# A change to a kernel

A Trainium2 kernel in raw Bass. Each change is traced through the code before it is run; then its result is given, and at the end why.

## The inputs

From the reference program:

~~~python
kernel_name = 'mk_xattn_seq_d1_seqx_r2_3ba68d'
~~~

The reference program's inputs, by name, type and shape:

~~~text
x: float32 [2, 2048, 512]
ctx_1024: float32 [2, 154, 512]
mask_BxS2_ik0: int32 [2, 154]
L0_xattn_ln0_w: float32 [512]
L0_xattn_ln0_b: float32 [512]
L0_xattn_qkv_w: float32 [1536, 512]
L0_xattn_sa_proj_w: float32 [512, 512]
L0_xattn_ln1_w: float32 [512]
L0_xattn_ln1_b: float32 [512]
L0_xattn_q_w: float32 [512, 512]
L0_xattn_k_w: float32 [512, 512]
L0_xattn_v_w: float32 [512, 512]
L0_xattn_ca_proj_w: float32 [512, 512]
L0_xattn_ln2_w: float32 [512]
L0_xattn_ln2_b: float32 [512]
L0_xattn_fc1_w: float32 [2048, 512]
L0_xattn_fc1_b: float32 [2048]
L0_xattn_fc2_w: float32 [512, 2048]
L0_xattn_fc2_b: float32 [512]
~~~

## The kernel

This version passes the check below. Parts that the changes do not touch are left out, as marked.

~~~python
import math
from contextlib import ExitStack
import concourse.bass as bass
from concourse import mybir
P = 128
ALU = mybir.AluOpType
ACT = mybir.ActivationFunctionType
F32 = mybir.dt.float32
F32R = mybir.dt.float32r
I32 = mybir.dt.int32
AX_X = mybir.AxisListType.X
HEAD_DIM = 32
HEADS_PER_GROUP = P // HEAD_DIM
TOK = 512
SUB = TOK // P
# ... lines 16 to 24 left out
    def sbuf(self, name, shape, dtype=F32):
        return self.stack.enter_context(self.nc.sbuf_tensor(f"{self.phase}_{name}", shape, dtype))
    def psum(self, name, shape):
        return self.stack.enter_context(self.nc.psum_tensor(f"{self.phase}_{name}", shape, F32))
    def sem(self, name):
        self.sems.append(self.nc.alloc_semaphore(f"{self.phase}_{name}"))
        return self.sems[-1]
# ... lines 32 to 435 left out
    second = first = 0
# ... lines 437 to 489 left out
def attention_phase(nc, name, q_t, k_t, v, out, keys, tiles_per_stage, mask_rows=None):
# ... lines 491 to 496 left out
    stages_per_group = tokens // batches // span
    groups = batches * groups_per_batch
    stages = groups * stages_per_group
    heads = HEADS_PER_GROUP
    scale = 1.0 / math.sqrt(HEAD_DIM)
    masked = mask_rows is not None
    base = 3 * HEAD_DIM
    score_rows = base + (2 if masked else 0)
    exp_rows = score_rows + 2
    long = keys >= TOK
    n_k = -(-keys // P)
# ... lines 508 to 518 left out
    ring = 3 if long else 2
    n_items = len(items)
    per_head = n_items // heads
# ... lines 522 to 524 left out
    p_slots = 8 if long else 4
# ... lines 526 to 530 left out
    n_sums = len(sum_ends)
# ... lines 532 to 546 left out
        at = 2 * sum_ends[p][1] + sum_lag
# ... lines 548 to 556 left out
    at = schedule.index(("first", n_parts - 1, 1))
# ... lines 558 to 564 left out
        at, (what, n, of) = schedule.index(after), job
# ... lines 566 to 573 left out
        last_sum = [job for job in schedule if job[0] == "add_up" and job[1] == (r + 1) * sums_per_tile - 1][0]
        of = last_sum[2]
# ... lines 576 to 589 left out
        what, number, of = job
# ... lines 591 to 600 left out
            if what == "second" and number == heads * (steps - n_k + tiles[-1]) + heads - 1:
                traffic.append((n, "k", j, of))
            if what == "weigh" and number == steps - n_k + tiles[-1]:
# ... lines 604 to 606 left out
    with ExitStack() as stack:
        m = Memory(nc, stack, name)
        k_move = m.sbuf("k_move", [P, heads, keys], F32R)
        k_hold = m.sbuf("k_hold", [P, heads, keys], F32R)
        q_hold = m.sbuf("q_hold", [P, heads, span], F32R)
        q_move = m.sbuf("q_move", [P, 2, heads, span], F32R)
        v_sb = m.sbuf("v_sb", [P, n_k, P])
        expo = m.sbuf("expo", [P, p_slots, heads, TOK])
        pair_sum = m.sbuf("pair_sum", [P, pair_slots, heads, TOK])
# ... lines 616 to 619 left out
        max_high = m.sbuf("max_high", [n_max, P], F32R)
        max_low = m.sbuf("max_low", [n_max, P], F32R)
# ... lines 622 to 625 left out
        first = m.psum("first", [P, ring, TOK])
        second = m.psum("second", [P, ring, TOK])
# ... lines 628 to 632 left out
        k_move_loaded = [m.sem(f"k_move_loaded{h}") for h in range(len(head_sets))]
        k_hold_loaded = [m.sem(f"k_hold_loaded{j}") for j in range(len(sets))]
        v_loaded = [m.sem(f"v_loaded{j}") for j in range(len(sets))]
        q_hold_loaded = [m.sem(f"q_hold_loaded{h}") for h in range(len(head_sets))]
        q_move_loaded = m.sem("q_move_loaded")
        max_loaded = m.sem("max_loaded")
        first_done = m.sem("first_done")
        first_read = m.sem("first_read")
# ... lines 641 to 643 left out
        second_done = m.sem("second_done")
# ... lines 645 to 647 left out
        total_done = m.sem("total_done")
# ... lines 649 to 651 left out
        mean_done = m.sem("mean_done")
        out_stored = [m.sem(f"out_stored{u}") for u in range(2)]
        waits_passed = m.sem("waits_passed")
        def ge(eng, sem, value, alone=False):
            if isinstance(value, int) and value <= 0:
                return
            if alone and not isinstance(value, int):
                wait_alone(eng, sem, value, waits_passed)
            else:
                eng.wait_ge(sem, value)
        k_count = 16 * (3 + masked)
        n_constants = 2 + masked
        with nc.Block() as block:
            @block.sync
            def _(sp):
                def stacked(dst, src, parts, rows, cols, sem):
                    for j, part in enumerate(parts):
                        sp.dma_start(dst[j * HEAD_DIM:(j + 1) * HEAD_DIM].bitcast(F32),
                                     src[part, rows, cols].rearrange("(a d) t -> d a t", d=HEAD_DIM)).then_inc(sem, 16)
                def group_of(g):
                    return g // groups_per_batch, g % groups_per_batch
                def mask_of(b, n_heads, k0, n):
                    return mask_rows[b, :, k0:k0 + n].unsqueeze(1).to_broadcast([2, n_heads, n])
                def load_k_move(g, h):
                    b, group = group_of(g)
                    a, n = head_sets[h][0], len(head_sets[h])
                    stacked(k_move[:, a:a + n], k_t, (0, 0, 1), bass.ds(group * P + a * HEAD_DIM, n * HEAD_DIM),
                            bass.ds(b * keys, keys), k_move_loaded[h])
                    if masked:
                        sp.dma_start(k_move[base:base + 2, a:a + n].bitcast(F32), mask_of(b, n, 0, keys)).then_inc(
                            k_move_loaded[h], 16)
                def load_k_hold(g, j):
                    b, group = group_of(g)
                    k0, n = sets[j][0] * width, len(sets[j]) * width
                    stacked(k_hold[:, :, k0:k0 + n], k_t, (0, 0, 1), bass.ds(group * P, P),
                            bass.ds(b * keys + k0, n), k_hold_loaded[j])
                    if masked:
                        sp.dma_start(k_hold[base:base + 2, :, k0:k0 + n].bitcast(F32), mask_of(b, heads, k0, n)).then_inc(
                            k_hold_loaded[j], 16)
# ... lines 691 to 696 left out
                def query_slice(i, r=0, n=span):
                    b, group = group_of(i // stages_per_group)
                    return group, bass.ds(b * (tokens // batches) + (i % stages_per_group) * span + r * TOK, n)
                def load_q_hold(i, h):
                    group, cols = query_slice(i)
                    a, n = head_sets[h][0], len(head_sets[h])
                    stacked(q_hold[:, a:a + n], q_t, (0, 1, 0), bass.ds(group * P + a * HEAD_DIM, n * HEAD_DIM), cols,
                            q_hold_loaded[h])
                def load_q_move(i):
                    group, cols = query_slice(i)
                    stacked(q_move[:, i % 2], q_t, (0, 1, 0), bass.ds(group * P, P), cols, q_move_loaded)
                def load_max(i):
                    ge(sp, first_read, n_reads * (i + 1), alone=True)
                    for row, src in ((score_rows, max_high), (score_rows + 1, max_low)):
                        sp.dma_start(q_move[row:row + 1, i % 2].rearrange("o a (s t) -> o (a s) t", t=P).bitcast(F32),
                                     src[:].bitcast(F32)).then_inc(max_loaded, 16)
                def store_out(i, r):
                    n = i * r_tiles + r
                    ge(sp, mean_done, n + 1, alone=True)
                    group, cols = query_slice(i, r, TOK)
                    sp.dma_start(out[bass.ds(group * P, P), cols], mean[:, r % n_acc]).then_inc(out_stored[r % n_acc], 16)
                def stage(i, g, qt):
# ... lines 719 to 721 left out
                    new_next = (qt + 1) % stages_per_group == 0 and not last
                    new_after = (qt + 2) % stages_per_group == 0 and not last2
                    after = (i + 2) // stages_per_group if isinstance(i, int) or stages_per_group == 1 else g + 1
# ... lines 725 to 754 left out
                for h in range(len(head_sets)):
# ... lines 756 to 758 left out
                    sp.wait_ge(first_done, per_head * (head_sets[h][-1] + 1))
# ... lines 760 to 775 left out
                for u in range(n_acc):
                    sp.wait_ge(out_stored[u], 16 * stages * r_tiles // n_acc)
            @block.gpsimd
            def _(pool):
                make_identity(nc, pool, identity, ident_done)
                pool.wait_ge(ident_done, 2)
                nc.gpsimd.memset(k_hold[base:base + 4].bitcast(F32), -1.0).then_inc(second_constants, 1)
                for u in range(2):
                    pool.wait_ge(second_constants, u + 1)
                    nc.gpsimd.memset(q_move[base:base + 4, u].bitcast(F32), 1.0).then_inc(second_constants, 1)
                pool.wait_ge(second_constants, 3)
                def add_pairs(i):
                    for n, (what, p) in enumerate(pool_ops):
                        if what == "pair":
# ... lines 790 to 794 left out
                            nc.gpsimd.tensor_tensor(pair_sum[0:width, p % pair_slots], expo[0:width, t % p_slots],
                                                    expo[0:width, (t + 1) % p_slots], ALU.add).then_inc(pool_done, 1)
                        else:
                            a, b = sum_ends[p]
                            ge(pool, pool_done, len(pool_ops) * i + n)
                            nc.gpsimd.tensor_tensor(pair_sum[0:width, a % pair_slots], pair_sum[0:width, a % pair_slots],
                                                    pair_sum[0:width, b % pair_slots], ALU.add).then_inc(pool_done, 1)
# ... lines 802 to 805 left out
            def _(pe):
                def first_pass(i, part):
                    n, half = part // parts, part % parts
                    a, s, k0 = items[n]
# ... lines 810 to 824 left out
                    if half == parts - 1:
                        mm.then_inc(first_done, 1)
                def turn_max(i):
                    ge(pe, row_max_done, i + 1)
                    nc.tensor.transpose(first[0:n_turned, 0, 0:P], row_max[:], identity[:]).then_inc(turned, 1)
                def second_pass(i, n):
                    t, a = n // heads, n % heads
                    r, k = t // n_k, t % n_k
                    if a == 0 and r == 0:
                        for j, tiles in enumerate(sets):
                            if k == tiles[0]:
                                ge(pe, k_hold_loaded[j], k_count * (i // stages_per_group + 1))
                    if n == 0:
                        ge(pe, q_move_loaded, 48 * (i + 1))
                        ge(pe, max_loaded, 32 * (i + 1))
                    held = n - ring if n >= ring else (heads * steps - 1 - n) // ring * ring + n - heads * steps
                    ge(pe, exp_done, heads * steps * i + held + 1)
                    nc.tensor.matmul(second[0:width, n % ring], k_hold[0:exp_rows, a, k * width:(k + 1) * width],
                                     q_move[0:exp_rows, i % 2, a, r * TOK:(r + 1) * TOK],
                                     start=True, stop=True).then_inc(second_done, 1)
                def weigh(i, t):
                    r, k = t // n_k, t % n_k
                    if r == 0:
                        for j, tiles in enumerate(sets):
                            if k == tiles[0]:
                                ge(pe, v_loaded[j], 16 * (i // stages_per_group + 1))
                    if k == 0:
                        ge(pe, weighted_read, i * r_tiles + r - n_acc + 1)
                    ge(pe, exp_done, heads * (steps * i + t) + heads)
                    for a in range(heads):
                        cols = slice(a * HEAD_DIM, (a + 1) * HEAD_DIM)
                        mm = nc.tensor.matmul(weighted[cols, r % n_acc], v_sb[0:width, k, cols],
                                              expo[0:width, t % p_slots, a], start=k == 0, stop=k == n_k - 1)
                    mm.then_inc(weighted_done, 1)
                def add_up(i, p):
                    r, k = p // sums_per_tile, p % sums_per_tile
                    a, b = sum_ends[p]
                    op = pool_ops.index(("sum", p) if b > a else ("pair", a))
                    slot = a % pair_slots
                    if k == 0:
                        ge(pe, sums_read, i * r_tiles + r - n_acc + 1)
                    ge(pe, pool_done, len(pool_ops) * i + op + 1)
                    for a in range(heads):
                        cols = slice(a * HEAD_DIM, (a + 1) * HEAD_DIM)
                        mm = nc.tensor.matmul(total[cols, r % n_acc], ones[0:width], pair_sum[0:width, slot, a],
                                              start=k == 0, stop=k == sums_per_tile - 1)
                    mm.then_inc(total_done, 1)
# ... lines 872 to 938 left out
            def _(dve):
                if masked:
                    nc.vector.memset(q_hold[base:base + 2].bitcast(F32), 1.0).then_inc(first_constants, 1)
# ... lines 942 to 944 left out
                def maxima(i, n):
                    a, s, k0 = items[n]
                    ge(dve, first_done, n_items * i + n + 1)
                    if long:
# ... lines 949 to 951 left out
                        nc.vector.tensor_reduce(part_max[:, a * r_tiles * SUB + s, k:k + 1], first[:, n % ring],
                                                AX_X, ALU.max).then_inc(first_read, 1)
                    else:
                        if n == 0:
                            ge(dve, turned, i)
                        at = a * r_tiles * SUB + s
                        nc.vector.tensor_reduce(
                            row_max[:, at:at + 2], first[:, n % ring, 0:2 * keys].rearrange("p (s k) -> p s k", k=keys),
                            AX_X, ALU.max).then_inc(first_read if n < n_items - 1 else row_max_done, 1)
                def split_max(i):
# ... lines 962 to 967 left out
                    nc.vector.tensor_copy(max_high[:], first[0:n_max, 0, 0:P]).then_inc(max_high_done, 1)
                    ge(dve, max_high_done, i + 1)
                    nc.vector.tensor_tensor(max_low[:], first[0:n_max, 0, 0:P], max_high[:].bitcast(F32),
                                            ALU.subtract).then_inc(first_read, 1 if long else 2)
                def divide(i, r, part):
                    n = i * r_tiles + r
                    if part < 2:
                        ge(dve, sums_read, n + 1)
                        ge(dve, mean_done, n)
                        cols = slice(part * (TOK // 2), (part + 1) * (TOK // 2))
                        nc.vector.reciprocal(inverse[:, cols], sums[:, cols]).then_inc(inverse_done, 1)
                    else:
# ... lines 980 to 983 left out
                        nc.vector.tensor_tensor(mean[:, u], unscaled[:], inverse[:], ALU.mult).then_inc(mean_done, 1)
# ... lines 985 to 999 left out
                for n in range(n_items):
# ... lines 1001 to 1003 left out
                with dve.Fori(1, stages - 1) as i:
                    stage(i, True, True)
                stage(stages - 1, True, False)
                for what, n, _ in tail:
                    if what == "divide":
                        for part in range(3):
                            divide(stages - 1, n, part)
def self_phase(nc, name, q_t, k_t, v, out, batches):
    tokens, features = q_t.shape[2], q_t.shape[1]
    keys = tokens // batches
    heads = HEADS_PER_GROUP
    groups_per_batch = features // P
    stages_per_group = keys // TOK
    groups = batches * groups_per_batch
    stages = groups * stages_per_group
    scale = 1.0 / math.sqrt(HEAD_DIM)
    base = 3 * HEAD_DIM
    exp_rows = base + 2
    n_k = keys // P
    n_items = heads * SUB * (keys // TOK)
    per_head = n_items // heads
# ... lines 1025 to 1032 stand in the diff
    ring = 3
# ... lines 1034 to 1043 stand in the diff
    def reads_until(i, n):
        if n < turn_after:
            return n_reads * i + n + (1 if isinstance(i, int) and i == 0 else 0)
        return n_reads * i + n + 1
    def reads_until_turned(i):
        if isinstance(i, int) and i == stages - 1:
            return n_reads * (i + 1)
        return n_reads * (i + 1) + turn_after
    def slot_free(i, slot, before):
        earlier = [n for n in range(before) if in_ring[n] == slot]
        turn = slot == turn_slot and before > turn_after
        if not earlier or (turn and earlier[-1] < turn_after):
            if turn:
                return reads_until_turned(i - 1) if not (isinstance(i, int) and i == 0) else 0
            if isinstance(i, int) and i == 0:
                return 0
            return reads_until(i - 1, [n for n in range(n_items) if in_ring[n] == slot][-1])
        return reads_until(i, earlier[-1])
    first_of = [[] for _ in range(blocks)]
    for n in range(n_items):
        at = n + ahead
# ... lines 1065 to 1074 stand in the diff
        half_sum = m.sbuf("half_sum", [P, 2, heads, TOK])
        ones = m.sbuf("ones", [P, HEAD_DIM])
        identity = m.sbuf("identity", [P, P])
        part_max = m.sbuf("part_max", [P, n_max, keys // TOK])
        row_max = m.sbuf("row_max", [P, n_max])
        max_high = m.sbuf("max_high", [n_max, P], F32R)
        max_low = m.sbuf("max_low", [n_max, P], F32R)
        unscaled = m.sbuf("unscaled", [P, TOK])
        mean = m.sbuf("mean", [P, TOK])
        first = m.psum("first", [P, ring, TOK])
        second = m.psum("second", [P, ring, TOK])
        weighted = m.psum("weighted", [P, TOK])
        total = m.psum("total", [P, TOK])
# ... lines 1088 to 1098 stand in the diff
        row_max_done = m.sem("row_max_done")
        turned = m.sem("turned")
        max_high_done = m.sem("max_high_done")
        second_done = m.sem("second_done")
        exp_done = m.sem("exp_done")
        pair_done = m.sem("pair_done")
        half_added = [m.sem(f"half_added{u}") for u in range(2)]
        weighted_done = m.sem("weighted_done")
        total_done = m.sem("total_done")
        weighted_read = m.sem("weighted_read")
        inverse_done = m.sem("inverse_done")
        mean_done = m.sem("mean_done")
        out_stored = m.sem("out_stored")
        waits_passed = m.sem("waits_passed")
        def ge(eng, sem, value, alone=False):
            if isinstance(value, int) and value <= 0:
                return
            if alone and not isinstance(value, int):
                wait_alone(eng, sem, value, waits_passed)
            else:
                eng.wait_ge(sem, value)
        with nc.Block() as block:
            @block.sync
            def _(sp):
                def stacked(dst, src, parts, rows, cols, sem):
                    for j, part in enumerate(parts):
                        sp.dma_start(dst[j * HEAD_DIM:(j + 1) * HEAD_DIM].bitcast(F32),
# ... lines 1126 to 1292 stand in the diff
                    for a in range(heads):
                        cols = slice(a * HEAD_DIM, (a + 1) * HEAD_DIM)
                        mm = nc.tensor.matmul(weighted[cols], v_sb[:, t, cols], expo[:, t % p_slots, a],
                                              start=t == 0, stop=t == n_k - 1)
                    mm.then_inc(weighted_done, 1)
# ... lines 1298 to 1344 stand in the diff
                    t, a = n // heads, n % heads
# ... lines 1346 to 1367 stand in the diff
                nc.vector.memset(ones[:], 1.0).then_inc(ones_done, 1)
                def maxima(i, n):
                    a, s, k0 = items[n]
                    ge(dve, first_done, n_items * i + n + 1)
                    if n == 0:
                        ge(dve, row_max_done, i)
                    k = k0 // TOK
                    nc.vector.tensor_reduce(part_max[:, a * SUB + s, k:k + 1], first[:, in_ring[n]], AX_X,
                                            ALU.max).then_inc(first_read, 1)
                    if n == n_items - 1:
                        ge(dve, first_read, reads_until(i, n))
                        ge(dve, turned, i)
                        nc.vector.tensor_reduce(row_max[:], part_max[:], AX_X, ALU.max).then_inc(row_max_done, 1)
                def split_max(i):
                    ge(dve, max_loaded, 32 * i)
                    ge(dve, turned, i + 1)
                    nc.vector.tensor_copy(max_high[:], first[0:n_max, turn_slot, 0:P]).then_inc(max_high_done, 1)
                    ge(dve, max_high_done, i + 1)
                    nc.vector.tensor_tensor(max_low[:], first[0:n_max, turn_slot, 0:P], max_high[:].bitcast(F32),
                                            ALU.subtract).then_inc(first_read, 1)
                def invert(i, part):
                    if part == 0:
                        ge(dve, total_done, n_sums * (i + 1))
                    cols = slice(part * (TOK // pieces), (part + 1) * (TOK // pieces))
                    nc.vector.reciprocal(total[:, cols], total[:, cols]).then_inc(inverse_done, 1)
                def divide(i):
                    ge(dve, inverse_done, pieces * (i + 1))
                    ge(dve, weighted_read, i + 1)
                    ge(dve, out_stored, 16 * i)
                    nc.vector.tensor_tensor(mean[:], total[:], unscaled[:], ALU.mult).then_inc(mean_done, 1)
                def period(i, with_last, with_next, with_after):
                    for j in range(blocks):
                        for at in range(per_block):
                            of, n = first_of[j][at]
                            if with_next if of == 1 else with_after:
# ... lines 1403 to 1411 stand in the diff
                for n in range(turn_after):
                    maxima(1, n)
                split_max(0)
                for n in range(turn_after, ahead):
                    maxima(1, n)
                period(0, False, True, True)
                with dve.Fori(1, stages - 2) as i:
                    period(i, True, True, True)
                period(stages - 2, True, True, False)
                period(stages - 1, True, False, False)
                for part in range(pieces):
                    invert(stages - 1, part)
                divide(stages - 1)
def context_phase(nc, ctx_t, mask, k_w, v_w, k_t, v, mask_rows):
    dim, keys = ctx_t.shape
    batches, batch_keys = mask.shape
    chunks = dim // P
    pieces = next(n for n in range(-(-keys // P), keys) if keys % n == 0)
    piece = keys // pieces
    assert keys <= TOK
    with ExitStack() as stack:
# ... lines 1433 to 1436 left out
        c_raw = m.sbuf("c_raw", [P, chunks, keys])
# ... lines 1438 to 1457 left out
        with nc.Block() as block:
            @block.sync
            def _(sp):
# ... lines 1461 to 1465 left out
                for part, src in ((0, bias_high), (1, bias_low)):
                    sp.dma_start(mask_rows[:, part], src[:].bitcast(F32)).then_inc(stored, 16)
                for g in range(chunks):
                    sp.wait_ge(result_ready, g + 1)
                    for part, src in ((0, k_high), (1, k_low)):
                        sp.dma_start(k_t[part, g * P:(g + 1) * P, :], src[:, g].bitcast(F32)).then_inc(stored, 16)
# ... lines 1472 to 1474 left out
                sp.wait_ge(stored, 16 * (2 + 2 * chunks + pieces))
            @block.scalar
            def _(act):
# ... lines 1478 to 1482 left out
                for g in range(chunks):
                    act.wait_ge(product_done, g + 1)
                    nc.scalar.activation(k_high[:, g], result[:, g, 0:keys], ACT.Copy).then_inc(k_high_done, 1)
            @block.vector
            def _(dve):
# ... lines 1488 to 1494 left out
                nc.vector.tensor_scalar(bias[:], mask_raw[:], -1.0, 1.0, ALU.mult, ALU.add).then_inc(bias_done, 1)
# ... lines 1496 to 1510 left out
            def _(pe):
                pe.wait_ge(split_done, 2)
                for g in range(chunks):
                    for c in range(chunks):
                        cols = slice(g * P, (g + 1) * P)
# ... lines 1516 to 1519 left out
                for n in range(pieces):
                    for c in range(chunks):
                        cols = slice(n * piece, (n + 1) * piece)
# ... lines 1523 to 1525 left out
def mlp_phase(nc, x_in, xn, w1, b1, w2, b2, out):
# ... lines 1527 to 1533 left out
    ring = 4
    slots = 2
    with ExitStack() as stack:
# ... lines 1537 to 1578 left out
        with nc.Block() as block:
            @block.sync
            def _(sp):
                x_view = x_in.rearrange("(t s p) d -> t p s d", p=P, s=SUB)
                out_view = out.rearrange("(t s p) d -> t p s d", p=P, s=SUB)
                def load_norm(t, u):
                    for part, to in ((0, xt_high), (1, xt_low)):
                        sp.dma_start(to[:, u].bitcast(F32), xn[part].rearrange("(c p) t -> p c t", p=P)[
                            :, :, bass.ds(t * TOK, TOK)]).then_inc(xn_loaded[u], 16)
                def load_x(t, u):
                    sp.dma_start(x[:, u], x_view[t]).then_inc(x_loaded[u], 16)
                def load_set(k):
# ... lines 1591 to 1593 left out
                    if k % 2 == 0:
                        src = w1.rearrange("(c p) n -> p c n", p=P)[:, :, j * per_set * P:(j + 1) * per_set * P]
                    else:
                        src = w2.rearrange("(k p) n -> p k n", p=P)[:, j * per_set:(j + 1) * per_set]
                    sp.dma_start(raw[:, k % 2], src).then_inc(w_loaded[k % 2], 16)
# ... lines 1599 to 1620 left out
            def _(pe):
                def first_product(t, u, j):
# ... lines 1623 to 1626 left out
                    if not (isinstance(t, int) and t == 0 and j < ring):
                        pe.wait_ge(gelu_done, steps * t + j - ring + 1)
                    cols = slice(j % per_set * P, (j % per_set + 1) * P)
# ... lines 1630 to 1634 left out
                def second_product(t, j):
# ... lines 1636 to 1638 left out
                    for s in range(SUB):
                        if j == 0 and not (isinstance(t, int) and t == 0):
                            pe.wait_ge(out_done, SUB * (t - 1) + s + 1)
                        cols = slice(s * P, (s + 1) * P)
# ... lines 1643 to 1657 left out
            def _(act):
# ... lines 1659 to 1664 left out
                def split_high(k):
                    act.wait_ge(w_loaded[k % 2], 16 * (k // 2 + 1))
                    to = w1_high if k % 2 == 0 else w2_high
                    nc.scalar.activation(to[:, k // 2], raw[:, k % 2], ACT.Copy).then_inc(w_high_done, 1)
# ... lines 1669 to 1678 left out
            def _(dve):
# ... lines 1680 to 1687 left out
                def add_bias(t, u):
                    dve.wait_ge(x_loaded[u], 16 * (t // 2 + 1))
                    for s in range(SUB):
                        nc.vector.tensor_tensor(x[:, u, s], x[:, u, s], b2_row[:], ALU.add).then_inc(bias_added, 1)
# ... lines 1692 to 1715 left out
def transformer_block(nc, x, ctx_t, mask, ln0_w, ln0_b, wq, wk, wv, sa_w, ln1_w, ln1_b, cq_w, ck_w, cv_w, ca_w,
# ... lines 1717 to 1721 left out
    q_t = scratch("q_t", [2, dim, tokens])
    k_t = scratch("k_t", [2, dim, tokens])
# ... lines 1724 to 1774 left out
~~~

## The check

Each version is built for the chip and then run in the instruction-level simulator with its race detector on. The run must end, and the outputs must be finite and agree with the reference within bounds. A version can fail by a data race, a semaphore race, a deadlock, NaN or inf, wrong values, a read of memory that it has not written, or a refusal by the build. The simulator fills memory that was never written with NaN and refuses most reads of bytes that still belong to an earlier tile. The race detector takes semaphore waits and drains, with what follows from them, as order. Queue order serves between TensorE's matmuls and transposes, except in the row-tile case below; on another engine it does not order a compute instruction's write after an earlier compute instruction's read, whatever the distance. It also counts as data races, when nothing orders them, two engines on one PSUM bank and 32-partition quadrant, reads included; two matmuls from different row tiles of one tiling mode into one bank and quadrant; and two Pool instructions in which different Q7 cores both read or both write the same 16 partitions, the cores being counted from each operand's start partition. A wait on an engine's compute instruction covers its earlier compute instructions. Most reads of SBUF or PSUM bytes last written under another tensor's name are refused, padding included.

## Change 1, to the kernel above

~~~diff
--- before.py
+++ after.py
@@ -1025,8 +1025,8 @@
     n_max = heads * SUB
     n_reads = n_items + 1
     n_seconds = heads * n_k
-    blocks = n_k
-    per_block = heads
+    blocks = n_k // 2
+    per_block = 2 * heads
     firsts_per_block = n_items // blocks
     ahead = per_head
     turn_after = 2
@@ -1034,10 +1034,13 @@
     p_slots = 8
     pieces = 4
     k_set = n_k // 4
+    q_slots = 4
+    round_stages = 2 * stages_per_group
+    rounds = stages // round_stages
     n_pairs = n_k // 2
     n_sums = 2
-    adds_per_stage = n_pairs // 2 - 1
-    sums_after = {4: [(-1, 0), (-1, 1)]}
+    n_adds = n_pairs + 1
+    late_sum, early_sum, invert_from, max_sent = 2, 7, 3, 6
     items = [(a, s, k0) for a in range(heads) for s in range(SUB) for k0 in range(0, keys, TOK)]
     in_ring = [0, 1] + [(n + turn_after) % ring for n in range(turn_after, n_items)]
     turn_slot = turn_after % ring
@@ -1065,10 +1068,8 @@
         first_of[n // firsts_per_block].append((1, at) if at < n_items else (2, at - n_items))
     with ExitStack() as stack:
         m = Memory(nc, stack, name)
-        k_move = m.sbuf("k_move", [P, heads, keys], F32R)
-        k_hold = m.sbuf("k_hold", [P, heads, keys], F32R)
-        q_hold = m.sbuf("q_hold", [P, heads, TOK], F32R)
-        q_move = m.sbuf("q_move", [P, 2, heads, TOK], F32R)
+        k = m.sbuf("k", [P, 2, heads, keys], F32R)
+        q = m.sbuf("q", [P, q_slots, heads, TOK], F32R)
         v_sb = m.sbuf("v_sb", [P, n_k, P])
         expo = m.sbuf("expo", [P, p_slots, heads, TOK])
         pair_sum = m.sbuf("pair_sum", [P, 2, heads, TOK])
@@ -1088,11 +1089,10 @@
         ident_done = m.sem("ident_done")
         ones_done = m.sem("ones_done")
         rows_set = m.sem("rows_set")
-        k_move_loaded = [m.sem(f"k_move_loaded{a}") for a in range(heads)]
-        k_hold_loaded = [m.sem(f"k_hold_loaded{j}") for j in range(4)]
+        k_loaded = [m.sem(f"k_loaded{a}") for a in range(heads)]
         v_loaded = [m.sem(f"v_loaded{j}") for j in range(4)]
-        q_hold_loaded = [m.sem(f"q_hold_loaded{a}") for a in range(heads)]
-        q_move_loaded = m.sem("q_move_loaded")
+        q_first_loaded = [m.sem(f"q_first_loaded{a}") for a in range(heads)]
+        q_loaded = m.sem("q_loaded")
         max_loaded = m.sem("max_loaded")
         first_done = m.sem("first_done")
         first_read = m.sem("first_read")
@@ -1126,167 +1126,149 @@
                                      src[part, rows, cols].rearrange("(a d) t -> d a t", d=HEAD_DIM)).then_inc(sem, 16)
                 def group_of(g):
                     return g // groups_per_batch, g % groups_per_batch
-                def load_k_move(g, a):
+                def load_k(g, u, a):
                     b, group = group_of(g)
-                    stacked(k_move[:, a:a + 1], k_t, (0, 0, 1), bass.ds(group * P + a * HEAD_DIM, HEAD_DIM),
-                            bass.ds(b * keys, keys), k_move_loaded[a])
-                def load_k_hold(g, j):
-                    b, group = group_of(g)
-                    k0, n = j * k_set * P, k_set * P
-                    stacked(k_hold[:, :, k0:k0 + n], k_t, (0, 0, 1), bass.ds(group * P, P), bass.ds(b * keys + k0, n),
-                            k_hold_loaded[j])
+                    stacked(k[:, u, a:a + 1], k_t, (0, 0, 1), bass.ds(group * P + a * HEAD_DIM, HEAD_DIM),
+                            bass.ds(b * keys, keys), k_loaded[a])
                 def load_v(g, j):
                     b, group = group_of(g)
                     k0 = j * k_set
                     sp.dma_start(v_sb[:, k0:k0 + k_set],
                                  v[bass.ds(b * keys + k0 * P, k_set * P), bass.ds(group * P, P)]
                                  .rearrange("(k p) d -> p k d", p=P)).then_inc(v_loaded[j], 16)
-                def query_slice(i):
-                    b, group = group_of(i // stages_per_group)
-                    return group, bass.ds(b * keys + (i % stages_per_group) * TOK, TOK)
-                def load_q_hold(i, a):
-                    group, cols = query_slice(i)
-                    stacked(q_hold[:, a:a + 1], q_t, (0, 1, 0), bass.ds(group * P + a * HEAD_DIM, HEAD_DIM), cols,
-                            q_hold_loaded[a])
-                def load_q_move(i):
-                    group, cols = query_slice(i)
-                    stacked(q_move[:, i % 2], q_t, (0, 1, 0), bass.ds(group * P, P), cols, q_move_loaded)
-                def load_max(i):
-                    ge(sp, first_read, reads_until_turned(i), alone=True)
-                    for row, src in ((base, max_high), (base + 1, max_low)):
-                        sp.dma_start(q_move[row:row + 1, i % 2].rearrange("o a (s t) -> o (a s) t", t=P).bitcast(F32),
-                                     src[:].bitcast(F32)).then_inc(max_loaded, 16)
-                def store_out(i):
-                    ge(sp, mean_done, i + 1, alone=True)
-                    group, cols = query_slice(i)
+                def query_slice(r, c):
+                    b, group = group_of(2 * r + c // stages_per_group)
+                    return group, bass.ds(b * keys + c % stages_per_group * TOK, TOK)
+                def load_q(r, c):
+                    group, cols = query_slice(r, c)
+                    stacked(q[:, c % q_slots], q_t, (0, 1, 0), bass.ds(group * P, P), cols, q_loaded)
+                def load_first_q(a):
+                    stacked(q[:, 0, a:a + 1], q_t, (0, 1, 0), bass.ds(a * HEAD_DIM, HEAD_DIM), bass.ds(0, TOK),
+                            q_first_loaded[a])
+                def store_out(r, c):
+                    ge(sp, mean_done, round_stages * r + c + 1, alone=True)
+                    group, cols = query_slice(r, c)
                     sp.dma_start(out[bass.ds(group * P, P), cols], mean[:]).then_inc(out_stored, 16)
-                def period(i, g, qt):
+                def period(r, c):
+                    i = round_stages * r + c
                     number = i if isinstance(i, int) else None
-                    has_next = number is None or number < stages - 1
-                    has_after = number is None or number < stages - 2
-                    new_next = (qt + 1) % stages_per_group == 0 and has_next
-                    new_after = (qt + 2) % stages_per_group == 0 and has_after
-                    after = (i + 2) // stages_per_group if number is not None else g + 1
-                    def heads_free(a):
-                        if has_after:
-                            ge(sp, first_done, n_items * (i + 1) + per_head * (a + 1), alone=True)
-                            load_q_hold(i + 2, a)
-                            if new_after:
-                                load_k_move(after, a)
-                    def k_free(j):
-                        if new_next:
-                            ge(sp, second_done, n_seconds * i + heads * k_set * (j + 1), alone=True)
-                            load_k_hold(g + 1, j)
+                    g, qt = 2 * r + c // stages_per_group, c % stages_per_group
+                    last_group = number is not None and number >= stages - stages_per_group
                     def v_free(j):
-                        if new_next:
+                        if qt == stages_per_group - 1 and not last_group:
                             ge(sp, weighted_done, n_k * i + k_set * (j + 1), alone=True)
                             load_v(g + 1, j)
-                    if has_next:
+                    if number is None or number < stages - 3:
                         ge(sp, second_done, n_seconds * i, alone=True)
-                        ge(sp, q_move_loaded, 48 * (i + 1), alone=True)
-                        load_q_move(i + 1)
-                    heads_free(0)
+                        ge(sp, q_loaded, 48 * (i + 2), alone=True)
+                        load_q(r, c + 3)
+                    if qt == 0 and not last_group:
+                        for a in range(heads):
+                            load_k(g + 1, (c // stages_per_group + 1) % 2, a)
                     if qt == 0 and number != 0:
                         ge(sp, weighted_done, n_k * i, alone=True)
                         load_v(g, 3)
-                    k_free(0)
-                    heads_free(1)
                     v_free(0)
                     if number != 0:
-                        store_out(i - 1)
-                    k_free(1)
-                    heads_free(2)
+                        store_out(r, c - 1)
                     v_free(1)
-                    k_free(2)
-                    heads_free(3)
-                    if has_next:
-                        load_max(i + 1)
                     v_free(2)
-                    k_free(3)
                 for a in range(heads):
-                    load_q_hold(0, a)
-                    load_k_move(0, a)
-                load_q_move(0)
-                sp.wait_ge(rows_set, 1)
+                    load_first_q(a)
+                    load_k(0, 0, a)
+                load_q(0, 1)
+                load_q(0, 2)
                 for j in range(4):
-                    load_k_hold(0, j)
                     load_v(0, j)
-                for a in range(heads):
-                    sp.wait_ge(first_done, per_head * (a + 1))
-                    load_q_hold(1, a)
-                sp.wait_ge(rows_set, 3)
-                load_max(0)
-                for qt in range(stages_per_group):
-                    period(qt, 0, qt)
-                with sp.Fori(1, groups - 1) as g:
-                    for qt in range(stages_per_group):
-                        period(g * stages_per_group + qt, g, qt)
-                for qt in range(stages_per_group):
-                    period((groups - 1) * stages_per_group + qt, groups - 1, qt)
-                store_out(stages - 1)
+                period(0, 0)
+                with sp.Fori(0, rounds - 1) as r:
+                    for c in range(1, round_stages + 1):
+                        period(r, c)
+                for c in range(1, round_stages):
+                    period(rounds - 1, c)
+                store_out(rounds - 1, round_stages - 1)
                 sp.wait_ge(out_stored, 16 * stages)
             @block.gpsimd
             def _(pool):
                 make_identity(nc, pool, identity, ident_done)
                 pool.wait_ge(ident_done, 2)
-                nc.gpsimd.memset(k_hold[base:base + 2].bitcast(F32), -1.0).then_inc(rows_set, 1)
                 for u in range(2):
-                    pool.wait_ge(rows_set, u + 1)
-                    nc.gpsimd.memset(q_move[base:base + 2, u].bitcast(F32), 0.0).then_inc(rows_set, 1)
-                pool.wait_ge(rows_set, 3)
-                def add_pair(i, p):
-                    u, t = p % 2, 2 * p
+                    ge(pool, rows_set, u)
+                    nc.gpsimd.memset(k[base:base + 2, u].bitcast(F32), -1.0).then_inc(rows_set, 1)
+                pool.wait_ge(rows_set, 2)
+                def add_pair(i, p, to):
+                    t = 2 * p
                     ge(pool, exp_done, n_seconds * i + heads * (t + 2))
-                    if 2 <= p < 4:
-                        ge(pool, total_done, n_sums * i)
-                        to = half_sum[:, u]
-                    else:
-                        ge(pool, half_added[u], 16 * (adds_per_stage * i + max(p // 2 - 1, 0)))
-                        to = pair_sum[:, u]
                     nc.gpsimd.tensor_tensor(to, expo[:, t % p_slots], expo[:, (t + 1) % p_slots], ALU.add).then_inc(
                         pair_done, 1)
-                def add_half(i, p):
-                    u = p % 2
-                    ge(pool, pair_done, n_pairs * i + p + 1, alone=True)
+                def add_half(i, p, u, part):
+                    ge(pool, pair_done, n_adds * i + p + 1, alone=True)
                     pool.dma_start(half_sum[:, u].rearrange("p a t -> p (a t)"),
-                                   pair_sum[:, u].rearrange("p a t -> p (a t)"), accum_op=ALU.add).then_inc(
+                                   pair_sum[:, part].rearrange("p a t -> p (a t)"), accum_op=ALU.add).then_inc(
                         half_added[u], 16)
                 def add_pairs(i):
-                    for p in range(n_pairs):
-                        add_pair(i, p)
-                        if p >= 2:
-                            add_half(i, p)
+                    ge(pool, total_done, n_sums * i - 1)
+                    add_pair(i, 0, half_sum[:, 0])
+                    ge(pool, total_done, n_sums * i)
+                    add_pair(i, 1, half_sum[:, 1])
+                    ge(pool, half_added[1], 48 * i)
+                    add_pair(i, 2, pair_sum[:, 0])
+                    add_half(i, 2, 0, 0)
+                    ge(pool, pair_done, n_adds * i)
+                    add_pair(i, 3, pair_sum[:, 1])
+                    add_half(i, 3, 1, 1)
+                    ge(pool, half_added[0], 32 * i + 16)
+                    add_pair(i, 4, pair_sum[:, 0])
+                    add_half(i, 4, 0, 0)
+                    ge(pool, half_added[1], 48 * i + 16)
+                    add_pair(i, 5, pair_sum[:, 1])
+                    add_half(i, 5, 1, 1)
+                    ge(pool, half_added[0], 32 * i + 32)
+                    add_pair(i, 6, pair_sum[:, 0])
+                    ge(pool, half_added[1], 48 * i + 32, alone=True)
+                    add_half(i, 6, 1, 0)
+                    add_pair(i, 7, pair_sum[:, 1])
+                    ge(pool, half_added[1], 48 * i + 48)
+                    ge(pool, pair_done, n_adds * i + n_pairs)
+                    nc.gpsimd.tensor_tensor(half_sum[:, 1], half_sum[:, 1], pair_sum[:, 1], ALU.add).then_inc(
+                        pair_done, 1)
                 add_pairs(0)
                 with pool.Fori(1, stages) as i:
                     add_pairs(i)
             @block.tensor
             def _(pe):
-                def first_pass(i, n):
+                def first_pass(r, c, n):
+                    i = round_stages * r + c
                     a, s, k0 = items[n]
                     if n % per_head == 0:
-                        ge(pe, q_hold_loaded[a], 48 * (i + 1))
-                        ge(pe, k_move_loaded[a], 48 * (i // stages_per_group + 1))
+                        if isinstance(i, int) and i == 0:
+                            pe.wait_ge(q_first_loaded[a], 48)
+                        elif a == 0:
+                            ge(pe, q_loaded, 48 * i)
+                        if c % stages_per_group == 0:
+                            ge(pe, k_loaded[a], 48 * (2 * r + c // stages_per_group + 1))
                     ge(pe, first_read, slot_free(i, in_ring[n], n))
-                    nc.tensor.matmul(first[:, in_ring[n]], q_hold[0:base, a, s * P:(s + 1) * P],
-                                     k_move[0:base, a, k0:k0 + TOK], start=True, stop=True).then_inc(first_done, 1)
+                    nc.tensor.matmul(first[:, in_ring[n]], q[0:base, c % q_slots, a, s * P:(s + 1) * P],
+                                     k[0:base, c // stages_per_group % 2, a, k0:k0 + TOK],
+                                     start=True, stop=True).then_inc(first_done, 1)
                 def turn_max(i):
                     ge(pe, first_read, slot_free(i + 1, turn_slot, turn_after))
                     ge(pe, row_max_done, i + 1)
                     nc.tensor.transpose(first[0:n_max, turn_slot, 0:P], row_max[:], identity[:]).then_inc(turned, 1)
-                def second_pass(i, n):
+                def second_pass(r, c, n):
+                    i = round_stages * r + c
                     t, a = n // heads, n % heads
-                    if a == 0 and t % k_set == 0:
-                        ge(pe, k_hold_loaded[t // k_set], 48 * (i // stages_per_group + 1))
                     if n == 0:
-                        ge(pe, q_move_loaded, 48 * (i + 1))
                         ge(pe, max_loaded, 32 * (i + 1))
                     held = n - ring if n >= ring else (n_seconds - 1 - n) // ring * ring + n - n_seconds
                     ge(pe, exp_done, n_seconds * i + held + 1)
-                    nc.tensor.matmul(second[:, n % ring], k_hold[0:exp_rows, a, t * P:(t + 1) * P],
-                                     q_move[0:exp_rows, i % 2, a], start=True, stop=True).then_inc(second_done, 1)
-                def weigh(i, t):
-                    if t % k_set == 0:
-                        ge(pe, v_loaded[t // k_set], 16 * (i // stages_per_group + 1))
+                    nc.tensor.matmul(second[:, n % ring],
+                                     k[0:exp_rows, c // stages_per_group % 2, a, t * P:(t + 1) * P],
+                                     q[0:exp_rows, c % q_slots, a], start=True, stop=True).then_inc(second_done, 1)
+                def weigh(r, c, t):
+                    i = round_stages * r + c
+                    if t % k_set == 0 and c % stages_per_group == 0:
+                        ge(pe, v_loaded[t // k_set], 16 * (2 * r + c // stages_per_group + 1))
                     if t == 0:
                         ge(pe, weighted_read, i)
                     ge(pe, exp_done, n_seconds * i + heads * (t + 1))
@@ -1298,47 +1280,53 @@
                 def add_up(i, n):
                     if n == 0:
                         ge(pe, mean_done, i)
-                    ge(pe, half_added[n], 16 * adds_per_stage * (i + 1))
+                        ge(pe, half_added[0], 32 * (i + 1))
+                    else:
+                        ge(pe, pair_done, n_adds * (i + 1))
                     for a in range(heads):
                         cols = slice(a * HEAD_DIM, (a + 1) * HEAD_DIM)
                         mm = nc.tensor.matmul(total[cols], ones[:], half_sum[:, n, a],
                                               start=n == 0, stop=n == n_sums - 1)
                     mm.then_inc(total_done, 1)
-                def batch(i, j, with_last, with_this):
-                    if j > 0 and with_this:
-                        weigh(i, j - 1)
-                    if j == 0 and with_last:
-                        weigh(i - 1, n_k - 1)
-                    for of, n in sums_after.get(j, ()):
-                        if with_this if of == 0 else with_last:
-                            add_up(i + of, n)
-                def period(i, with_last, with_next, with_after):
+                tiles_of = n_k // blocks
+                def batch(r, c, j, with_last, with_this):
+                    for t in range(tiles_of * (j - 1), tiles_of * j):
+                        if t >= 0 and with_this:
+                            weigh(r, c, t)
+                        if t < 0 and with_last:
+                            weigh(r, c - 1, t + n_k)
+                    if j == late_sum and with_last:
+                        add_up(round_stages * r + c - 1, 1)
+                    if j == early_sum and with_this:
+                        add_up(round_stages * r + c, 0)
+                def period(r, c, with_last, with_next, with_after):
                     for j in range(blocks):
                         for at in range(per_block):
                             of, n = first_of[j][at]
                             if with_next if of == 1 else with_after:
-                                first_pass(i + of, n)
+                                first_pass(r, c + of, n)
                             if of == 2 and n == turn_after - 1 and with_next:
-                                turn_max(i + 1)
-                            second_pass(i, j * per_block + at)
-                        batch(i, j, with_last, True)
+                                turn_max(round_stages * r + c + 1)
+                            second_pass(r, c, j * per_block + at)
+                        batch(r, c, j, with_last, True)
                 pe.wait_ge(ident_done, 2)
                 pe.wait_ge(ones_done, 1)
                 for n in range(n_items):
-                    first_pass(0, n)
+                    first_pass(0, 0, n)
                 for n in range(turn_after):
-                    first_pass(1, n)
+                    first_pass(0, 1, n)
                 turn_max(0)
                 for n in range(turn_after, ahead):
-                    first_pass(1, n)
-                pe.wait_ge(rows_set, 3)
-                period(0, False, True, True)
-                with pe.Fori(1, stages - 2) as i:
-                    period(i, True, True, True)
-                period(stages - 2, True, True, False)
-                period(stages - 1, True, False, False)
-                for j in range(5):
-                    batch(stages, j, True, False)
+                    first_pass(0, 1, n)
+                pe.wait_ge(rows_set, 2)
+                period(0, 0, False, True, True)
+                with pe.Fori(0, rounds - 1) as r:
+                    for c in range(1, round_stages + 1):
+                        period(r, c, True, True, True)
+                for c in range(1, round_stages):
+                    period(rounds - 1, c, True, c < round_stages - 1, c < round_stages - 2)
+                for j in range(late_sum + 1):
+                    batch(rounds - 1, round_stages, j, True, False)
             @block.scalar
             def _(act):
                 def exponential(i, n):
@@ -1346,22 +1334,35 @@
                     if a == 0:
                         ge(act, weighted_done, n_k * i + t - p_slots + 1)
                         if t % 2 == 0:
-                            ge(act, pair_done, n_pairs * i + (t - p_slots) // 2 + 1)
+                            p = (t - p_slots) // 2
+                            ge(act, pair_done, n_adds * i + p + 1 if p >= 0 else n_adds * (i - 1) + p + n_pairs + 1)
                     ge(act, second_done, n_seconds * i + n + 1)
                     nc.scalar.activation(expo[:, t % p_slots, a], second[:, n % ring], ACT.Exp, scale=scale).then_inc(
                         exp_done, 1)
+                def load_max(r, c):
+                    ge(act, first_read, reads_until_turned(round_stages * r + c), alone=True)
+                    for row, src in ((base, max_high), (base + 1, max_low)):
+                        act.dma_start(q[row:row + 1, c % q_slots].rearrange("o a (s t) -> o (a s) t", t=P).bitcast(F32),
+                                      src[:].bitcast(F32)).then_inc(max_loaded, 16)
                 def take_weighted(i):
                     ge(act, weighted_done, n_k * (i + 1))
                     ge(act, mean_done, i)
                     nc.scalar.activation(unscaled[:], weighted[:], ACT.Copy).then_inc(weighted_read, 1)
-                def period(i, with_last):
+                def period(r, c, with_last, with_next):
+                    i = round_stages * r + c
                     for n in range(n_seconds):
                         exponential(i, n)
                         if n == per_block + 1 and with_last:
                             take_weighted(i - 1)
-                period(0, False)
-                with act.Fori(1, stages) as i:
-                    period(i, True)
+                        if n == (max_sent + 1) * per_block - 1 and with_next:
+                            load_max(r, c + 1)
+                load_max(0, 0)
+                period(0, 0, False, True)
+                with act.Fori(0, rounds - 1) as r:
+                    for c in range(1, round_stages + 1):
+                        period(r, c, True, True)
+                for c in range(1, round_stages):
+                    period(rounds - 1, c, True, c < round_stages - 1)
                 take_weighted(stages - 1)
             @block.vector
             def _(dve):
@@ -1403,9 +1404,9 @@
                                 maxima(i + of, n)
                             if of == 2 and n == turn_after - 1 and with_next:
                                 split_max(i + 1)
-                            if with_last and 5 <= j < 5 + pieces and at == 1:
-                                invert(i - 1, j - 5)
-                            if with_last and j == 5 + pieces and at == 1:
+                            if with_last and invert_from <= j < invert_from + pieces and at == 1:
+                                invert(i - 1, j - invert_from)
+                            if with_last and j == invert_from + pieces and at == 1:
                                 divide(i - 1)
                 for n in range(n_items):
                     maxima(0, n)
~~~

### Trace

1. Hunks in order.
   - Constants: `blocks = n_k // 2`, `per_block = 2 * heads`, new `q_slots`, `round_stages`, `rounds`, `n_adds`, and sum and invert positions.
   - Memory: `k_move`/`k_hold` become `k` with 2 group slots; `q_hold`/`q_move` become `q` with 4 stage slots.
   - Semaphores: `k_loaded[a]`, `q_first_loaded[a]` and `q_loaded` replace five names.
   - Sync: loads rewritten, `load_max` removed, loop by rounds.
   - Pool: `k` rows memset; `add_pairs` unrolled, with a ninth add.
   - PE: new slots and waits, add positions and round loop.
   - ACT: takes `load_max`; new `pair_done` count.
   - DVE: invert and divide positions.

2. Shapes. `add_pairs` reaches p = 7 and `early_sum` is 7, so n_pairs = 8, n_k = 16, keys = 2048 and stages_per_group = 4. Then blocks = 8, per_block = 8, n_items = n_seconds = 64, n_reads = 65, per_head = ahead = 16 and round_stages = 8. `first_of` gives (1, 16..63) in blocks 0 to 5 and (2, 0..15) in blocks 6 and 7. The group count is not printed; the loops need it even.

3. Does SBUF still fit? Bytes per partition: k 65536, q 32768, v_sb 8192, expo 65536, pair_sum 16384, half_sum 16384, ones 128, identity 512, part_max 256, row_max 64, max_high and max_low 1024, unscaled and mean 4096. The sum is 210880. The Trainium skill's SBUF page leaves about 208 KiB = 212992 after the DMA scratch. It fits by about 2,000 bytes. PSUM stays at 3 + 3 + 1 + 1 = 8 banks.

4. Slots. Stage i = 8r + c uses q slot c % 4 = i % 4, and the k slot is c // 4 % 2, which is 0 again for c = 8..10. Pre-loop i = 0, loop 1..8(rounds-1), tail up to stages-1: every stage occurs once. The local `k = k0 // TOK` in `maxima` shadows the tensor only there.

5. Are the max rows of q written before being read, now that their memset is gone? `exp_rows` is 98, so rows 96 and 97 are read; `load_max` writes exactly those two, and `second_pass` waits `max_loaded, 32 * (i + 1)`. Pool writes k rows 96 and 97 in both slots before PE passes `rows_set` 2. Written first.

6. ACT's `load_max(r, c + 1)` at n = 55. It waits for first_read 65(i+2)+2, which needs `split_max(i+1)` in block 6. PE issues `turn_max` at at = 1 of that block, before second pass 49, which needs exps only to 46. No cycle. `split_max` waits `max_loaded, 32 * i` before overwriting max_high, so that reuse is ordered.

7. Pool adds for stage i. half_sum[0] receives p0, then DMAs p2 and p4 (32 per stage); half_sum[1] receives p1, then DMAs p3, p5 and p6 (48), then p7 by tensor_tensor. Pair_sum[0] is rewritten at p4 after half_added[0] 32i+16, at p6 after 32i+32, and at the next p2 after 48(i+1) on half_added[1]. Pair_sum[1] is rewritten at p5 after 48i+16, p7 after 48i+32, and the next p3 after pair_done 9(i+1). Accumulates into one half never overlap. p0 waits for total_done 2i-1, which is `add_up(i-1, 0)`; p1 waits for 2i. ACT's old-stage count, 9(i-1)+p+9 with p = -4..-1, gives pairs 4 to 7. Every number agrees.

8. Order of sums. `add_up(i, 0)` in block 7 waits for mean_done i; `divide(i-1)` is in DVE block 7, at 1, after inverts in blocks 3 to 6. `add_up(i-1, 1)` comes after PE block 2, ahead of the first invert. p1 of the next stage waits for that add, while ACT needs it only at t = 10, block 5. The weights in batch 0 finish before ACT's `take_weighted` at n = 9. Nothing waits on itself.

9. Steady q loads. Period i frees slot (i+3) % 4 by second_done 64i, then waits `q_loaded, 48 * (i + 2)`, so stages 1 to i+2 have landed before stage i+3 is issued. PE's 48(i+2) for stage i+2 is therefore exact for i ≥ 0. That covers stage 2 onward and leaves stage 1.

10. Stage 1: the prologue issues `load_q(0, 1)` and then `load_q(0, 2)` with nothing between. Both call `stacked(..., q_loaded)`, three DMAs of +16 each, so six DMAs and 96 counts are in flight on one semaphore. PE's `first_pass(0, 1, 0)` has i = 1, a = 0 and does `ge(pe, q_loaded, 48 * i)`, that is 48. Can 48 be made of stage 2's increments? The Trainium skill's DMA page says completion is not FIFO per issuing engine, and that two in-flight DMAs on one semaphore can let a wait pass before the earlier has landed. PE's earlier waits are on ident_done, ones_done, q_first_loaded, k_loaded and first_read; none orders stage 1's landing before stage 2's. The sync engine's own wait for 96 comes later and does not bind PE. So the wait of 48 can be met by different increments, and PE may read slot 1 of q early.

11. The k counterpart. Prologue `load_k(0, 0, a)` adds 48 to k_loaded[a]; PE waits for 48 in `first_pass(0, 0, 16a)`. Then `period(0, 0)` has qt == 0: `second_done` at value 0 is skipped by `if isinstance(value, int) and value <= 0`, `q_loaded` 96 says nothing about k, and `load_k(1, 1, a)` adds another 48 to the same semaphore. The wait of 48 for group 0 can again be filled by group 1's DMAs. For g ≥ 1 the wait second_done 256g lies after every first pass of stage 4g, hence after PE's k_loaded wait of 48(g+1); only the first period is exposed. The removed code held its next q and k loads behind `first_done` counts.

12. v loads. Per j there is one DMA per group, issued after weighted_done of the old one, with PE's wait already passed. `load_v(g, 3)` at qt = 0 is skipped only for number 0, which the prologue loads. Sound. Stores: `store_out` waits for mean_done, and `divide` for out_stored 16i, exact.

13. Weighing. Space, slots, sums and ACT's DMA hold, and no cycle appears. Two prologue places share a semaphore between unordered loads: q_loaded at 48 and k_loaded[a] at 48. Both are visible from program order alone, whatever the timing. A data race on q or k follows from the same cause, but the ambiguous wait is met first. The forecast is a semaphore race.

Verdict before the run: it fails with a semaphore race (chance of passing: 10 in 100).

### Result

The version failed with a semaphore race.

~~~text
SemaphoreRace: PE (I-3381) waits for semaphore $115 self_q_loaded >= 48, which can be met by SP (I-2544) (incremented it to 16), SP (I-2545) (incremented it to 32), SP (I-2546) (incremented it to 48) and also by SP (I-2544) (incremented it to 16), SP (I-2545) (incremented it to 32), SP (I-2546) (incremented it to 48), SP (I-2547) (incremented it to 64), SP (I-2548) (incremented it to 80), SP (I-2549) (incremented it to 96), SP (I-2557) (incremented it to 144): on hardware the wait may pass after either.
~~~

## Trying a fix

Step 10 found it: SP I-2544 to I-2546 are `load_q(0, 1)`, I-2547 to I-2549 `load_q(0, 2)`; PE I-3381 wants 48. Holding the second load until `q_loaded` reaches 48 cures this; step 11's first-period slip on `k_loaded[a]` needs the same wait.

~~~diff
--- before.py
+++ after.py
@@ -1165,4 +1165,6 @@
                     if qt == 0 and not last_group:
                         for a in range(heads):
+                            if number == 0:
+                                sp.wait_ge(k_loaded[a], 48)
                             load_k(g + 1, (c // stages_per_group + 1) % 2, a)
                     if qt == 0 and number != 0:
@@ -1178,4 +1180,5 @@
                     load_k(0, 0, a)
                 load_q(0, 1)
+                sp.wait_ge(q_loaded, 48)
                 load_q(0, 2)
                 for j in range(4):
~~~

Each added wait orders the later load's increments after the 48 that PE counts, so they cannot stand in for them. Both waits depend only on DMAs already issued, so no cycle arises, and no count or byte total changes. Later loads already follow the waits they need. The remaining risk is a fault hidden behind this message, most likely around ACT's `load_max` or the Pool sums. Chance of passing: 83 in 100.

The patched version passed the check.

The run confirms the whole patch under the check; it was not run on a chip. The second hunk, the wait for `q_loaded`, cures the fault that the message names and gives up the overlap of stage 1's and stage 2's q loads. Neither hunk was tested alone. "needs the same wait" is unproven and likely false: SP's wait for `q_loaded` 96 counts increments that should land after group 0's k loads, so the wait for `k_loaded[a]` is likely redundant.

## Why change 1 failed

The deciding rule is on the Trainium skill's DMA page: in-flight DMAs that share a semaphore can fill an earlier wait. When a wait counts DMA increments, an increment that it does not count is harmless only when it is ordered after the wait, or after the increments that the wait counted.

Before the change, `load_q_hold(1, a)` had a semaphore per head and followed `first_done`, and `load_q_move(i + 1)` was issued only after `q_move_loaded` reached 48(i+1). By the same page a chip could be harmed: PE could read q slot 1 stale (not run).

The trace in hindsight. The forecast before the change's run was right, and step 10 decided it.

Step 11 is wrong in "q_loaded 96 says nothing about k", and with it likely in "only the first period is exposed". SP issued group 0's k loads before stages 1 and 2. By the DMA page these 32-partition loads should each use all 16 engines, and each engine's increment lands after that engine's earlier writes. So the full 96 likely puts `load_k(1, 1, a)` after group 0's landing even without the patched version's wait for `k_loaded[a]`. Queue order alone would not do so. Step 13's "Two prologue places" should likely be one: by the same full 96, `load_k(1, 1, a)`, which stands in `period(0, 0)`, likely comes after group 0's landing. Its "or k" is unproven for the same reason.

Step 11's last sentence holds for `load_q_hold` and `load_k_move` only: the removed `load_q_move` and `load_k_hold` waited on `second_done`. Step 1's "five names" should be four: `k_move_loaded`, `k_hold_loaded`, `q_hold_loaded` and `q_move_loaded`.

To carry over. When a change prefetches several loads on one semaphore, check for each wait that every increment it does not count is ordered after the wait or after the increments it counts, and begin with the prologue, where the steady loop's wait is absent.
